# GCN source-row gather: one tile in every second turn moves from the Pool indirect gather to single-row loads on the SP queue

A Trainium2 kernel in raw Bass, reviewed for correctness before it was run.

## The reference

~~~python
import numpy as np
import jax
import jax.numpy as jnp
def _softmax(x, axis=-1):
    return jax.nn.softmax(x, axis=axis)
def _gelu(x):
    return jax.nn.gelu(x, approximate=True)
def _silu(x):
    return jax.nn.silu(x)
def _sigmoid(x):
    return jax.nn.sigmoid(x)
def _layernorm(x, axis=-1, eps=1e-05):
    m = jnp.mean(x, axis=axis, keepdims=True)
    v = jnp.var(x, axis=axis, keepdims=True)
    return (x - m) / jnp.sqrt(v + eps)
def _scatter_add(tgt, idx, src, axis=0):
    return tgt.at[idx].add(src)
def _segment_sum(src, seg, n):
    return jax.ops.segment_sum(src, seg, n)
kernel_name = 'mk_gnn_resnorm_d2_gnn_r16_10d177'
def setup_inputs(seed: int=0):
    np.random.seed(seed)
    _w = jnp.asarray
    def _rec_inputs():
        import jax
        import jax.numpy as jnp
        _gk = jax.random.key(seed)
        x = -0.000202 + 1 * jax.random.normal(jax.random.fold_in(_gk, 1), (6250, 128), jnp.float32)
        _s = jax.random.randint(jax.random.fold_in(_gk, 2), (100000,), 0, 6250, jnp.int32)
        _d = jax.random.randint(jax.random.fold_in(_gk, 3), (100000,), 0, 6250, jnp.int32)
        _loop = jnp.arange(6250, dtype=jnp.int32)
        src = jnp.concatenate([_s, _d, _loop])
        dst = jnp.concatenate([_d, _s, _loop])
        _o = jnp.argsort(dst, stable=True)
        src = src[_o]
        dst = dst[_o]
        edge_type_4 = jax.random.randint(jax.random.fold_in(_gk, 12), (206250,), 0, 4, jnp.int32)
        edge_weight = jax.random.uniform(jax.random.fold_in(_gk, 13), (206250,), jnp.float32, 0.0, 0.999999)
        return (x, src, dst, edge_type_4, edge_weight)
    x, src, dst, edge_type_4, edge_weight = _rec_inputs()
    def _L0_gnn_setup():
        import jax, jax.numpy as jnp
        import numpy as np
        N_TYPES = 4
        NEG_SLOPE = 0.01
        def _conv(x, row, col, edge_type, edge_weight, W, b):
            N = x.shape[0]
            deg = jax.ops.segment_sum(jnp.ones(col.shape[0], dtype=x.dtype), col, num_segments=N)
            deg_inv_sqrt = jnp.where(deg > 0, deg ** (-0.5), jnp.zeros((), x.dtype))
            norm = deg_inv_sqrt[row] * deg_inv_sqrt[col] * edge_weight
            xw = jnp.einsum('ni,tio->tno', x, W)
            x_j = xw[edge_type, col] * norm[:, None]
            out = jax.ops.segment_sum(x_j, row, num_segments=N) + b
            return jax.nn.leaky_relu(out, negative_slope=NEG_SLOPE)
        key = jax.random.key(seed)
        ks = jax.random.split(key, 10)
        N, d, E = (3125, 128, 625000)
        x = jax.random.normal(ks[0], (N, d), dtype=jnp.float32)
        edge_index = jax.random.randint(ks[1], (2, E), 0, N, dtype=jnp.int64 if jax.config.jax_enable_x64 else jnp.int32)
        edge_type = jax.random.randint(ks[2], (E,), 0, N_TYPES)
        edge_attr = jax.random.uniform(ks[3], (E,), dtype=jnp.float32)
        bound = float(np.sqrt(6.0 / (d + d)))
        W1 = jax.random.uniform(ks[4], (N_TYPES, d, d), minval=-bound, maxval=bound, dtype=jnp.float32)
        W2 = jax.random.uniform(ks[5], (N_TYPES, d, d), minval=-bound, maxval=bound, dtype=jnp.float32)
        W3 = jax.random.uniform(ks[6], (N_TYPES, d, d), minval=-bound, maxval=bound, dtype=jnp.float32)
        b1 = jnp.zeros((d,), jnp.float32)
        b2 = jnp.zeros((d,), jnp.float32)
        b3 = jnp.zeros((d,), jnp.float32)
        return {'x': x, 'edge_index': edge_index, 'edge_type': edge_type, 'edge_attr': edge_attr, 'W1': W1, 'b1': b1, 'W2': W2, 'b2': b2, 'W3': W3, 'b3': b3}
    _L0_gnn_all = _L0_gnn_setup()
    _L0_gnn_in = {k: v for k, v in _L0_gnn_all.items() if k in ('W1', 'b1', 'W2', 'b2', 'W3', 'b3')}
    del _L0_gnn_all
    def _L1_gnn_setup():
        import jax, jax.numpy as jnp
        import numpy as np
        N_NODES = 3125
        N_EDGES = 100000
        IN_CH = 128
        OUT_CH = 64
        HEADS = 2
        NEG_SLOPE = 0.2
        key = jax.random.key(seed)
        ks = jax.random.split(key, 8)
        x = jax.random.normal(ks[0], (N_NODES, IN_CH), dtype=jnp.float32)
        edge_index = jax.random.randint(ks[1], (2, N_EDGES), 0, N_NODES, dtype=jnp.int64)
        edge_weight = jax.random.uniform(ks[2], (N_EDGES,), dtype=jnp.float32)
        W = jax.random.normal(ks[3], (IN_CH, HEADS * OUT_CH), dtype=jnp.float32) * (1.0 / np.sqrt(IN_CH))
        att_src = jax.random.normal(ks[4], (HEADS, OUT_CH), dtype=jnp.float32) * (1.0 / np.sqrt(OUT_CH))
        att_dst = jax.random.normal(ks[5], (HEADS, OUT_CH), dtype=jnp.float32) * (1.0 / np.sqrt(OUT_CH))
        bias = jnp.zeros((HEADS * OUT_CH,), dtype=jnp.float32)
        return {'x': x, 'edge_index': edge_index, 'edge_weight': edge_weight, 'W': W, 'att_src': att_src, 'att_dst': att_dst, 'bias': bias}
    _L1_gnn_all = _L1_gnn_setup()
    _L1_gnn_in = {k: v for k, v in _L1_gnn_all.items() if k in ('W', 'att_src', 'att_dst', 'bias')}
    del _L1_gnn_all
    return {'x': x, 'src': src, 'dst': dst, 'edge_type_4': edge_type_4, 'edge_weight': edge_weight, 'L0_gnn_W1': _L0_gnn_in['W1'], 'L0_gnn_b1': _L0_gnn_in['b1'], 'L0_gnn_W2': _L0_gnn_in['W2'], 'L0_gnn_b2': _L0_gnn_in['b2'], 'L0_gnn_W3': _L0_gnn_in['W3'], 'L0_gnn_b3': _L0_gnn_in['b3'], 'L1_gnn_W': _L1_gnn_in['W'], 'L1_gnn_att_src': _L1_gnn_in['att_src'], 'L1_gnn_att_dst': _L1_gnn_in['att_dst'], 'L1_gnn_bias': _L1_gnn_in['bias']}
def reference(x, src, dst, edge_type_4, edge_weight, L0_gnn_W1, L0_gnn_b1, L0_gnn_W2, L0_gnn_b2, L0_gnn_W3, L0_gnn_b3, L1_gnn_W, L1_gnn_att_src, L1_gnn_att_dst, L1_gnn_bias):
    import jax
    import jax.numpy as jnp
    def _L0_gnn_ref(x, edge_index, edge_type, edge_attr, W1, b1, W2, b2, W3, b3):
        import jax, jax.numpy as jnp
        import numpy as np
        N_TYPES = 4
        NEG_SLOPE = 0.01
        def _conv(x, row, col, edge_type, edge_weight, W, b):
            N = x.shape[0]
            deg = jax.ops.segment_sum(jnp.ones(col.shape[0], dtype=x.dtype), col, num_segments=N)
            deg_inv_sqrt = jnp.where(deg > 0, deg ** (-0.5), jnp.zeros((), x.dtype))
            norm = deg_inv_sqrt[row] * deg_inv_sqrt[col] * edge_weight
            xw = jnp.einsum('ni,tio->tno', x, W)
            x_j = xw[edge_type, col] * norm[:, None]
            out = jax.ops.segment_sum(x_j, row, num_segments=N) + b
            return jax.nn.leaky_relu(out, negative_slope=NEG_SLOPE)
        row, col = (edge_index[0], edge_index[1])
        z1 = _conv(x, row, col, edge_type, edge_attr, W1, b1)
        z2 = _conv(z1, row, col, edge_type, edge_attr, W2, b2)
        z3 = _conv(z2, row, col, edge_type, edge_attr, W3, b3)
        return (x + z1 + z2 + z3) / 4
    def _L1_gnn_ref(x, edge_index, edge_weight, W, att_src, att_dst, bias):
        import jax, jax.numpy as jnp
        import numpy as np
        N_NODES = 3125
        N_EDGES = 100000
        IN_CH = 128
        OUT_CH = 64
        HEADS = 2
        NEG_SLOPE = 0.2
        x_masked = x * (x != 0.0).astype(x.dtype)
        n = x.shape[0]
        xp = (x_masked @ W).reshape(n, HEADS, OUT_CH)
        loops = jnp.arange(n, dtype=edge_index.dtype)
        src = jnp.concatenate([edge_index[0], loops])
        dst = jnp.concatenate([edge_index[1], loops])
        a_src = jnp.einsum('nhc,hc->nh', xp, att_src)
        a_dst = jnp.einsum('nhc,hc->nh', xp, att_dst)
        alpha = jax.nn.leaky_relu(a_src[src] + a_dst[dst], NEG_SLOPE)
        m = jax.ops.segment_max(alpha, dst, num_segments=n)
        e = jnp.exp(alpha - m[dst])
        s = jax.ops.segment_sum(e, dst, num_segments=n)
        alpha = e / (s[dst] + 1e-16)
        msg = alpha[:, :, None] * xp[src]
        out = jax.ops.segment_sum(msg, dst, num_segments=n)
        return out.reshape(n, HEADS * OUT_CH) + bias
    edge_index = jnp.stack([src, dst])
    x = _layernorm(x + _L0_gnn_ref(x, edge_index, edge_type_4, edge_weight, L0_gnn_W1, L0_gnn_b1, L0_gnn_W2, L0_gnn_b2, L0_gnn_W3, L0_gnn_b3), axis=-1)
    x = _layernorm(x + _L1_gnn_ref(x, edge_index, edge_weight, L1_gnn_W, L1_gnn_att_src, L1_gnn_att_dst, L1_gnn_bias), axis=-1)
    return x
_drawn_inputs = setup_inputs
def setup_inputs(seed=0):
    import zlib
    import numpy as np
    out = dict(_drawn_inputs(seed))
    spreads = {'L0_gnn_b1': (0.0, 0.486),
     'L0_gnn_b2': (0.0, 2.0),
     'L0_gnn_b3': (0.0, 2.0),
     'L1_gnn_bias': (0.0, 0.1)}
    factors = {'edge_weight': 8.0,
     'L0_gnn_W1': 4.376,
     'L0_gnn_W2': 8.0,
     'L0_gnn_W3': 8.0,
     'L1_gnn_att_src': 3.029,
     'L1_gnn_att_dst': 4.972}
    for name, (base, spread) in spreads.items():
        noise = np.random.default_rng([zlib.crc32(name.encode()), seed]).standard_normal(out[name].shape)
        drawn = base * np.exp(spread * noise) if base else spread * noise
        out[name] = jnp.asarray(drawn.astype(out[name].dtype))
    for name, factor in factors.items():
        out[name] = (out[name] * factor).astype(out[name].dtype)
    return out
~~~

## The kernel before

This version passed the check below.

Parts that the change does not touch are left out, as marked.

~~~python
from contextlib import ExitStack
import concourse.bass as bass
from concourse import mybir
F32, BF16 = mybir.dt.float32, mybir.dt.bfloat16
I32, U32, U16 = mybir.dt.int32, mybir.dt.uint32, mybir.dt.uint16
ALU = mybir.AluOpType
ACT = mybir.ActivationFunctionType
AX = mybir.AxisListType
P = 128
N_NODES, D, N_EDGES, N_TYPES, HEADS = 6250, 128, 206250, 4, 2
HC = D // HEADS
NB = -(-N_NODES // P)
FULL, REST = N_NODES // P, N_NODES % P
PAD_NODE = NB * P
NBINS = NB + 1
COLS = -(-N_EDGES // P)
LAST_COLS = N_EDGES - (P - 1) * COLS
SPAN = 31
HIST = 26
BW = NB + 1
PARTS = 4
MARK = 1 << 13
GROUPS = [slice(g * 8, min((g + 1) * 8, SPAN)) for g in range(4)]
HALVES = [slice(0, 16), slice(16, SPAN)]
EDGES_PAD = P * COLS
BIG = 2.0 ** 100
NO_NODE = -1.0
# ... lines 28 to 37 left out
GAT = Plan(tiles=4, part=1, ring=8)
ROW = HEADS * (HC + 1) + HEADS
GAT_W = ROW + HEADS
C = 7
CHUNKS = [slice(c * C, (c + 1) * C) for c in range(NB // C)]
DIVIDED = [3, 4, 5]
DVE_LAST = 3
# ... lines 45 to 47 left out
SORT = Turns(COLS // SPAN, 4)
CH = 4
CCOLS = COLS // CH
CSPANS = SORT.steps // CH
TURN = SPAN
RING_TURNS = 3
RING = RING_TURNS * TURN
RB = 117
CSTEPS = 4 * RB
SLOT_TILES = CH * CSTEPS
GP = 4
ALL_GROUPS = SLOT_TILES // GP
GRP = Turns(ALL_GROUPS - 3, 9)
ADDS = GRP.steps + 1
DONE_FROM = (3 * CSTEPS + CCOLS) // GP
BATCHES = [range(0, 1)] + [range(n + 1, n + 1 + GP) for n in range(0, NB - 1, GP)]
NBATCH = len(BATCHES)
ROLL = 8
GAT_GROUPS = EDGES_PAD // (GAT.tiles * P)
AHEAD = BW - 2
SUBS = [(0, 7), (8, 15), (16, 23), (24, TURN - 1)]
FOURS = [range(t, min(t + 4, TURN)) for t in range(0, TURN, 4)]
assert len(FOURS) == ROLL
assert CCOLS == CSPANS * TURN and CSTEPS >= CCOLS + BW + 1 and GRP.steps % 3 == 0
assert GP * (DONE_FROM + 1) == 3 * CSTEPS + CCOLS + 1 and DONE_FROM + NBATCH < GRP.steps and NB % GP == 1
class Step:
    def __init__(self, plan, base, i=None):
        self.plan, self.base, self.i = plan, base, i
    def live(self, lag):
        return self.i is not None or 0 <= self.base + lag < self.plan.steps
    def slot(self, lag):
        return (self.base + lag) % self.plan.ring
    def at(self, lag, times=1, plus=0):
        c = (self.base + lag) * times + plus
        return c if self.i is None else self.i * (self.plan.ring * times) + c
    def landed(self, lag, earlier=0, dmas=1):
        c = 16 * dmas * ((self.base + lag) // self.plan.ring + 1 + earlier)
        return c if self.i is None else self.i * (16 * dmas) + c
def run_steps(eng, plan, behind, ahead, body, last=0):
    whole = (plan.steps - ahead - behind - last) // plan.ring
    start, end = behind, behind + whole * plan.ring
    for q in range(-ahead, start):
# ... lines 90 to 105 left out
    def loose(self, ins):
        ins.then_inc(self.sem, 1)
        self.n += 1
        self.eng.wait_ge(self.sem, self.n - 1)
def gnn_kernel(nc, x, src, dst, etype, weight, w1, b1, w2, b2, w3, b3, w_gat, att_src, att_dst,
               bias_gat, out):
    ctx = ExitStack()
    with ctx:
        def sb(name, shape, dt=F32, scope=ctx):
            return scope.enter_context(nc.sbuf_tensor(name, shape, dt))
        def sem(name):
            return ctx.enter_context(nc.semaphore(name))
        gcn_slots = nc.dram_tensor("gcn_slots", [SLOT_TILES * P, PARTS], BF16).ap()
        counted = nc.dram_tensor("counted", [P, 1], F32).ap()
        by_dst = [nc.dram_tensor(f"by_dst_{n}", [EDGES_PAD + GAT.tiles * P, 1], dt).ap()
                  for n, dt in (("src", I32), ("dst", F32))]
        gcn_tables = [nc.dram_tensor(f"gcn_table{n}", [NB * P * N_TYPES, D], F32).ap() for n in range(2)]
        gat_table = nc.dram_tensor("gat_table", [NB * P + 1, ROW], F32).ap()
        iota = sb("iota", [P, P])
        iota_b = sb("iota_b", [P, P], BF16)
        ident = sb("ident", [P, P])
        ident_b = sb("ident_b", [P, P], BF16)
        before_b = sb("before_b", [P, P], BF16)
        ones_b = sb("ones_b", [P, P], BF16)
        before = sb("before", [P, P])
        ones = sb("ones", [P, P])
        zeros = sb("zeros", [P, NBINS], BF16)
        w_all = sb("w_all", [P, 3, N_TYPES * D])
        w_att = sb("w_att", [P, D])
        w_row = sb("w_row", [P, GAT_W])
        first_idx = sb("first_idx", [P, TURN], U32)
        first_sel = sb("first_sel", [RB, TURN])
        pad_row = sb("pad_row", [1, ROW])
        att_tmp = sb("att_tmp", [P, 2, D])
        bias = sb("bias", [P, 4, D])
        att = sb("att", [P, 2, D])
        inv_deg = sb("inv_deg", [P, NB])
# ... lines 143 to 223 left out
        tail.close()
        sort.close()
        loaded = ExitStack()
        sel = sb("sel", [RB, CH * 4, CCOLS], F32, loaded)
        loaded.close()
        acc_all = sb("acc", [P, NB + GP - 1, GAT_W])
        acc = acc_all[:, 0:NB, :]
        loaded = ExitStack()
        tiles = sb("tiles", [RB, CH * 4, P * PARTS], BF16, loaded)
        field = sb("field", [RB, 2, 3, 4 * P], F32, loaded)
        part_u = sb("part_u", [RB, 3, 4 * P], U16, loaded)
        loaded.close()
        z = sb("z", [P, NB, D])
        part_0 = sb("part_0", [RB, P], U16)
        stats = sb("stats", [P, NB, 6])
        mv = sb("mv", [P, NB, 2])
        src_plane = sb("src_plane", [P, GAT_GROUPS * GAT.tiles], I32)
        gcn_scope = ExitStack()
        rec_idx = sb("rec_idx", [P, CH * CCOLS], U32, gcn_scope)
        rec_lo = sb("rec_lo", [P, SLOT_TILES], BF16, gcn_scope)
        rec_w = sb("rec_w", [P, SLOT_TILES], F32, gcn_scope)
        g_rows = sb("g_rows", [P, RING, D], F32, gcn_scope)
        g_hot = sb("g_hot", [P, 3, GP, P], F32, gcn_scope)
        listing = ExitStack()
        row_no = sb("row_no", [65, CSTEPS], F32, listing)
        row_i = sb("row_i", [65, CSTEPS], I32, listing)
        gat_group = sb("gat_group", [1, GAT.groups], F32, listing)
        listing.close()
        g_step = sb("g_step", [P, 3, GP, D], F32, gcn_scope)
        gcn_scope.close()
        T, R = GAT.tiles, GAT.ring
        e_dst = sb("e_dst", [P, R, T])
        a_lo = sb("a_lo", [P, R, T])
        a_roll = sb("a_roll", [P, ROLL, T, ROW])
        a_rows = sb("a_rows", [P, R, T, ROW])
        a_miss = sb("a_miss", [P, 4, T, P], BF16)
        a_hot = sb("a_hot", [P, R, T, P])
# ... lines 261 to 273 left out
        bank = [ctx.enter_context(nc.psum_tensor(f"bank{k}", [P, 512], F32)) for k in range(4)]
        wide = ctx.enter_context(nc.psum_tensor("wide", [P, 2, HEADS, T, P], F32))
# ... lines 276 to 279 left out
        s_plan, s_planned = sem("s_plan"), sem("s_planned")
        s_vals = sem("s_vals")
        s_wide = sem("s_wide")
        s_keys, s_total, s_upto, s_first, s_field = (sem(n) for n in ("s_keys", "s_total", "s_upto", "s_first", "s_field"))
        s_at, s_at2 = sem("s_at"), sem("s_at2")
        s_lower, s_ranked, s_picked, s_pos, s_pos2 = (sem(n) for n in ("s_lower", "s_ranked", "s_picked", "s_pos", "s_pos2"))
        s_val2, s_pv, s_packed, s_sums = sem("s_val2"), sem("s_pv"), sem("s_packed"), sem("s_sums")
        s_turned, s_run, s_wrote = sem("s_turned"), sem("s_run"), sem("s_wrote")
        s_key, s_fewer, s_node = sem("s_key"), sem("s_fewer"), sem("s_node")
        s_count, s_counted, s_list = sem("s_count"), sem("s_counted"), sem("s_list")
        s_tile, s_sel, s_flip = [sem(f"s_tile{c}") for c in range(CH)], sem("s_sel"), sem("s_flip")
        s_idx, s_rec = sem("s_idx"), sem("s_rec")
        s_idx0, s_flip0, s_field0, s_quarter = sem("s_idx0"), sem("s_flip0"), sem("s_field0"), sem("s_quarter")
        s_tiled, s_starts = sem("s_tiled"), sem("s_starts")
        s_gen, s_gend, s_gst, s_gsc = (sem(n) for n in ("s_gen", "s_gend", "s_gst", "s_gsc"))
        s_hot, s_cnt = sem("s_hot"), sem("s_cnt")
        s_sqrt = sem("s_sqrt")
        s_g = [sem(f"s_g{k}") for k in range(len(FOURS))]
        s_land, s_copied, s_ghot, s_gpe, s_gadd = (sem(n) for n in ("s_land", "s_copied", "s_ghot", "s_gpe", "s_gadd"))
        s_z = [sem(f"s_z{l}") for l in range(4)]
        s_tT = sem("s_tT")
        s_tc = sem("s_tc")
        s_tm = sem("s_tm")
        s_tr = sem("s_tr")
        s_tw = [sem(f"s_tw{k}") for k in range(4)]
        s_ln, s_ln2 = sem("s_ln"), sem("s_ln2")
        s_row = sem("s_row")
        s_third, s_added = sem("s_third"), sem("s_added")
        s_den, s_divided = sem("s_den"), sem("s_divided")
        s_one = sem("s_one")
        s_gtw = sem("s_gtw")
        s_el = [sem(f"s_el{k}") for k in range(R)]
        sa = {n: sem(f"sa_{n}") for n in ("lo", "miss", "cand", "T", "hotT", "scale", "node", "p", "msg",
                                          "pv", "add", "max", "m1", "m2", "m3", "m4", "m5", "e1", "e2",
                                          "e3", "part1", "part2", "part3", "part4")}
        s_ag = [sem(f"s_ag{k}") for k in range(R)]
        s_src = sem("s_src")
# ... lines 317 to 327 left out
        def sums_of(j):
            return bank[(2, 3, 5)[j % 3]]
        def spread(ap, shape):
            return ap.to_broadcast(shape)
        def product_bank(b):
# ... lines 333 to 346 left out
        def _(sp):
            def load_edges(name, dram, tile):
                flat = dram.rearrange("(o n) -> o n", o=1)
                for low, high in ((0, P - 16), (P - 16, P - 1)):
                    part = flat[0:1, low * COLS:high * COLS].rearrange("o (p c) -> (o p) c", p=high - low)
                    sp.dma_start(tile[low:high, :], part).then_inc(s_in[name], 16)
                sp.dma_start(tile[P - 1:P, 0:LAST_COLS], flat[0:1, (P - 1) * COLS:]).then_inc(s_in[name], 16)
            sp.wait_ge(s_fill, 4)
            load_edges("dst", dst, dst_i)
# ... lines 356 to 372 left out
            sp.dma_start(dst_next[0:P - 1, :],
                         dst[COLS:].rearrange("(n o) -> n o", o=1)[0:(P - 2) * COLS + 1:COLS, :],
                         allow_slow_non_contiguous=True).then_inc(s_in["next"], 16)
            for n in range(2):
                sp.dma_start(by_dst[n][EDGES_PAD:, 0].rearrange("(p t) -> p t", p=P), pads[n][:, :]
# ... lines 378 to 385 left out
            for n in range(4):
                sp.dma_start(quarters[:, n * SLOT_TILES:(n + 1) * SLOT_TILES], nothing[:, :]
                             ).then_inc(s_pads, 16)
            def write_table(layer, table):
                for b in range(NB):
                    k = b % 4
                    sp.wait_ge(s_tr, layer * NB + b + 1)
                    width = table.shape[1]
                    sp.dma_start(table[b * P:(b + 1) * P, :],
                                 rows[:, k, 0:width]).then_inc(s_tw[k], 16)
            gcn_wide = [t.rearrange("(n t) f -> n (t f)", t=N_TYPES) for t in gcn_tables]
            write_table(0, gcn_wide[0])
            sp.wait_ge(s_paired, 1)
            gcn_tiles = gcn_slots.rearrange("(c k r e) t -> c r k (e t)", c=CH, k=4, e=P)
            sp.dma_start(tiles[:, 0:1, :], gcn_tiles[0][:, 0:1, :]).then_inc(s_quarter, 16)
            sp.wait_ge(s_quarter, 16)
            sp.dma_start(tiles[:, 1:4, :], gcn_tiles[0][:, 1:4, :]).then_inc(s_tile[0], 16)
            sp.wait_ge(s_tile[0], 16)
            for c in range(1, CH):
                sp.dma_start(tiles[:, 4 * c:4 * c + 4, :], gcn_tiles[c]).then_inc(s_tile[c], 16)
            write_table(1, gcn_wide[1])
            groups = by_dst[0][0:EDGES_PAD, 0].rearrange("(n g p t) -> n p g t", n=CSPANS, p=P, t=GAT.tiles)
            planes = src_plane[:, :].rearrange("p (n g t) -> p n g t", n=CSPANS, t=GAT.tiles)
            for n in range(CSPANS):
                sp.dma_start(planes[:, n, :, :], groups[n]).then_inc(s_src, 16)
            write_table(2, gcn_wide[0])
            sp.wait_ge(s_row, 1)
            sp.dma_start(gat_table[NB * P:, :], pad_row[:, :]).then_inc(s_gtw, 16)
            for c, cs in enumerate(CHUNKS):
                sp.wait_ge(s_one, c + 1)
                sp.dma_start(gat_table[0:NB * P, :].rearrange("(b p) w -> p b w", p=P)[:, cs, :], acc[:, cs, 0:ROW]
                             ).then_inc(s_gtw, 16)
            dst_groups = by_dst[1][0:EDGES_PAD, 0].rearrange("(g p t) -> p g t", p=P, t=T)
            def body(q):
                if q.live(2):
                    group = sp.value_load(gat_at[0:1, bass.ds(q.at(2), 1), 0], min_val=0, max_val=GAT_GROUPS - 1)
                    if q.live(2 - R):
                        wait_apart(sp, sa["cand"], q.at(2 - R, 1, 1), s_apart)
                    sp.dma_start(e_dst[:, q.slot(2), :].unsqueeze(1), dst_groups[:, bass.ds(group, 1), :]
                                 ).then_inc(s_el[q.slot(2)], 16)
                if q.live(0):
                    tile = sp.value_load(gat_at[0:1, bass.ds(q.at(0), 1), 0], min_val=0, max_val=GAT_GROUPS - 1)
                    slot = sp.value_load(gat_at[0:1, bass.ds(q.at(0), 1), 1], min_val=0, max_val=ROLL - 1)
                    if q.live(-R):
                        wait_apart(sp, sa["msg"], q.at(-R, 1, 1), s_apart)
                    wait_apart(sp, s_land, tile + (3 * CH * CCOLS + 1), s_apart)
                    sp.dma_start(a_rows[:, q.slot(0), :, :].rearrange("p t k -> p (t k)").unsqueeze(1),
                                 a_roll[:, bass.ds(slot, 1), :, :].rearrange("p g t k -> p g (t k)")
# ... lines 434 to 442 left out
            sp.dma_start(out[FULL * P:, :], xs[0:REST, FULL, :]).then_inc(s_out, 16)
            sp.wait_ge(s_out, 16 * (len(CHUNKS) + 1))
        @block.gpsimd
        def _(pool):
# ... lines 447 to 465 left out
            def body(q):
                if not q.live(0):
                    return
                k = q.slot(0)
                wait_apart(pool, s_run, q.at(0, 1, 1), s_apart)
                wait_apart(pool, s_at2, q.at(0, 1, 1), s_apart)
                if q.live(-1):
                    wait_apart(pool, s_wrote, q.at(-1, 16, 16), s_apart)
                pool.indirect_dma_start(
                    out=gcn_slots, out_offset=bass.IndirectOffsetOnAxis(ap=at_u[:, k:k + 1], axis=0),
                    in_=run[:, k, :], in_offset=None).then_inc(s_wrote, 16)
            pool.wait_ge(s_pads, 96)
            run_steps(pool, SORT, 1, 0, body)
            def place_all(first_op, key, cols, starts_at):
# ... lines 480 to 483 left out
                def done(ins, i=None):
# ... lines 485 to 487 left out
                    count = first_op + n
                    wait_apart(pool, s_gen, count if i is None else i * loop_ops + count, s_apart)
                done(nc.gpsimd.memset(place[:, cols], 0.0))
                done(nc.gpsimd.memset(base[:, 0:1], 0.0))
                done(nc.gpsimd.memset(base[:, 1:2], 0.0))
                before_loop = n
                with pool.Fori(0, BW) as i:
# ... lines 495 to 505 left out
                    pool.dma_start(counted[:, :], got[:, width - 1:width],
                                   allow_slow_non_contiguous=True).then_inc(s_gend, 16)
                    wait_apart(pool, s_gend, i * 32 + (16 + s_gend_from[0]), s_apart)
                    pool.dma_start(others[:, 0, :], counted.rearrange("p o -> (p o)").partition_broadcast(P)
                                   ).then_inc(s_gend, 16)
                    wait_apart(pool, s_gend, i * 32 + (32 + s_gend_from[0]), s_apart)
                    done(nc.gpsimd.tensor_tensor(others[:, 1, :], others[:, 0, :], below[:, :], ALU.mult), i)
                    half = P // 2
# ... lines 514 to 529 left out
            pool.wait_ge(s_pair, 32)
            pool.wait_ge(s_wrote, 16 * SORT.steps)
            fell = pool.value_load(falls_i[0:1, 0:1], min_val=0, max_val=2 * P)
            with pool.If(fell < 1):
                pool.sem_inc(s_paired, 1)
            with pool.Else():
# ... lines 536 to 549 left out
                with pool.Fori(0, COLS // SPAN) as i:
                    at = bass.ds(i * SPAN, SPAN)
                    nc.gpsimd.tensor_copy(at_stage[:, :], place[:, at]).then_inc(s_gst, 1)
                    for n in range(PARTS):
                        nc.gpsimd.tensor_copy(rec_stage[:, :, n].bitcast(U16), vals[:, n, at].bitcast(U16)
                                              ).then_inc(s_gst, 1)
                    wait_apart(pool, s_gst, i * (PARTS + 1) + (PARTS + 1), s_apart)
                    for c in range(SPAN):
                        pool.indirect_dma_start(
                            out=gcn_slots, out_offset=bass.IndirectOffsetOnAxis(ap=at_stage[:, c:c + 1], axis=0),
                            in_=rec_stage[:, c, :], in_offset=None).then_inc(s_gsc, 16)
                    wait_apart(pool, s_gsc, i * (16 * SPAN) + (64 + 16 * SPAN), s_apart)
                place_all(ops, dst_hi[:, :, 0], slice(0, COLS), None)
                with pool.Fori(0, COLS // SPAN) as i:
                    at = bass.ds(i * SPAN, SPAN)
                    nc.gpsimd.tensor_copy(at_stage[:, :], place[:, at]).then_inc(s_gst, 1)
                    for n, tile in enumerate((src_i, dst_f)):
                        nc.gpsimd.tensor_copy(pair_stage[n][:, :], tile[:, at]).then_inc(s_gst, 1)
                    wait_apart(pool, s_gst, i * 3 + ((PARTS + 1) * SORT.steps + 3), s_apart)
                    for n in range(2):
                        for c in range(SPAN):
                            pool.indirect_dma_start(
                                out=by_dst[n], out_offset=bass.IndirectOffsetOnAxis(
                                    ap=at_stage[:, c:c + 1], axis=0),
                                in_=pair_stage[n][:, c:c + 1], in_offset=None,
                            ).then_inc(s_wrote, 16)
                    wait_apart(pool, s_wrote, i * (32 * SPAN) + (16 * SORT.steps + 32 * SPAN), s_apart)
                pool.sem_inc(s_paired, 1)
            def pass_landed(layer, n):
                q, u = divmod(n, len(FOURS))
                tiles_n = len(FOURS[u])
                pool.wait_ge(s_g[u], 16 * tiles_n * (SORT.steps * layer + q + 1))
                pool.sem_inc(s_land, tiles_n)
            for layer in range(3):
                for k in range(4):
                    pool.wait_ge(s_tw[k], 16 * (layer + 1) * len(range(k, NB, 4)))
                if layer:
                    pool.wait_ge(s_copied, layer * GRP.steps)
                for q in range(SORT.steps):
                    c, u = divmod(q, CSPANS)
                    if q == 0 and not layer:
                        pool.wait_ge(s_idx0, 1)
                    if (q == 1 or c and u == 0) and not layer:
                        pool.wait_ge(s_idx, c + 1)
                    for low, high in SUBS:
                        steps = CSTEPS * c + u * TURN + high + 1 - RING + AHEAD
                        if u < RING_TURNS:
                            last = u * TURN + high - RING == -1
                            steps = CSTEPS * c if last else steps - CSTEPS + CCOLS
                        if q >= RING_TURNS:
                            wait_apart(pool, s_copied, layer * GRP.steps - (-steps // GP), s_apart)
                        for t in range(low, high + 1):
                            tile = TURN * q + t
                            at = rec_idx[:, tile:tile + 1] if q else first_idx[:, t:t + 1]
                            pool.indirect_dma_start(
                                out=g_rows[:, tile % RING, :], out_offset=None, in_=gcn_tables[layer % 2],
                                in_offset=bass.IndirectOffsetOnAxis(ap=at, axis=0),
                            ).then_inc(s_g[t // 4], 16)
                            n = q * len(FOURS) + t // 4
                            if t == FOURS[t // 4][-1] and n:
                                pass_landed(layer, n - 1)
                pass_landed(layer, SORT.steps * len(FOURS) - 1)
            for c, cs in enumerate(CHUNKS):
                pool.wait_ge(s_tr, 3 * NB + (c + 1) * C)
                nc.gpsimd.memset(acc_v[:, cs, :, HC:], 1.0).then_inc(s_one, 1)
            pool.wait_ge(s_gtw, 16 * (len(CHUNKS) + 1))
            pool.wait_ge(s_src, 16 * CSPANS)
            def rolled(g):
                return 3 * 16 * SORT.steps * len(FOURS[g % ROLL]) + 16 * T * (g // ROLL + 1)
            for g in range(GAT_GROUPS):
                if g >= ROLL:
                    need = pool.value_load(gat_need[0:1, g - ROLL:g - ROLL + 1], min_val=1, max_val=GAT.steps)
                    wait_apart(pool, sa["cand"], need, s_apart)
                for t in range(T):
                    n = g * T + t
                    pool.indirect_dma_start(
                        out=a_roll[:, g % ROLL, t, :], out_offset=None, in_=gat_table,
                        in_offset=bass.IndirectOffsetOnAxis(ap=src_plane[:, n:n + 1].bitcast(U32), axis=0),
                    ).then_inc(s_g[g % ROLL], 16)
                if g:
                    wait_apart(pool, s_g[(g - 1) % ROLL], rolled(g - 1), s_land)
            wait_apart(pool, s_g[(GAT_GROUPS - 1) % ROLL], rolled(GAT_GROUPS - 1), s_land)
        @block.scalar
        def _(act):
            act.wait_ge(s_const, 2)
            two = [P, COLS, 2]
            act.wait_ge(s_key, 1)
# ... lines 637 to 653 left out
            def span_body(q):
# ... lines 655 to 657 left out
                if of_block(q, -2):
                    b = q.at(-2)
                    act.wait_ge(s_tm, q.at(-2, 1, 1))
                    if of_block(q, -6):
                        act.wait_ge(s_tw[q.slot(-2)], q.landed(-6))
                    nc.scalar.activation(rows[:, q.slot(-2), :], bank[5][:, :], ACT.Copy,
                                         scale=inv_deg[:, bass.ds(b, 1)]).then_inc(s_tr, 1)
                if q.live(2):
                    w = q.slot(2) % 2
                    if q.live(0):
                        act.wait_ge(s_picked, q.at(0, 1, 1))
                    for g, cs in enumerate(GROUPS):
                        act.wait_ge(s_lower, q.at(2, len(GROUPS), g + 1))
                        n = cs.stop - cs.start
                        nc.scalar.copy(ranked[:, w, cs, :].rearrange("p c b -> p (c b)"),
# ... lines 673 to 697 left out
            for c in range(CH):
                steps = slice(c * CSTEPS, (c + 1) * CSTEPS)
                for n, plane in ((1, rec_lo), (2, rec_w)):
                    act.wait_ge(s_flip, 3 * c + n + 1)
                    nc.scalar.copy(plane[:, steps], plane_bank(c, n)[:, 0:CSTEPS]).then_inc(s_rec, 1)
            act.wait_ge(s_rec, 2 * CH)
            act.wait_ge(s_count, 9)
# ... lines 705 to 712 left out
            def scale_rows(layer):
                ahead = []
                def rows_of(n):
                    for b in BATCHES[n]:
                        act.wait_ge(s_tm, (layer + 1) * NB + b + 1)
                        act.wait_ge(s_tw[b % 4], 16 * (tw_before(layer + 1, b % 4) + b // 4))
                        nc.scalar.activation(rows[:, b % 4, :], product_bank(b), ACT.Copy,
                                             scale=inv_deg[:, b:b + 1]).then_inc(s_tr, 1)
# ... lines 721 to 752 left out
                def scale(q, values):
                    j = q.slot(0) % 3
                    *slots, tile = values
                    if q.live(-3) or layer:
                        act.wait_ge(s_gpe, q.at(-3, 1, GRP.steps * layer + 1))
                    act.wait_ge(s_land, tile + (CH * CCOLS * layer + 1))
                    for k in range(GP):
                        last = nc.scalar.activation(g_step[:, j, k, :].unsqueeze(1),
                                                    g_rows[:, bass.ds(slots[k], 1), :],
                                                    ACT.Copy, scale=rec_w[:, bass.ds(q.at(0, GP, k), 1)])
                    last.then_inc(s_copied, 1)
                run_steps(act, GRP, 3, 0, body, NBATCH + 1)
            for layer in range(3):
# ... lines 766 to 813 left out
        def _(pe):
            pe.wait_ge(s_const, 2)
            pe.wait_ge(s_hot, 1)
            nc.tensor.matmul(bank[1][:, 256:256 + BW], lo_hot[:, 0, 0, :], zeros[:, 0:BW],
                             start=True, stop=False).then_inc(s_cnt, 1)
            with pe.Fori(0, COLS // (2 * HIST)) as i:
                for h in range(2):
# ... lines 821 to 824 left out
)
                    last.then_inc(s_cnt, 1)
            nc.tensor.matmul(bank[1][:, 256:256 + BW], lo_hot[:, 0, 0, :], zeros[:, 0:BW],
                             start=False, stop=True).then_inc(s_cnt, 1)
            pe.wait_ge(s_plan, 1)
            nc.tensor.matmul(bank[1][:, 64:64 + NB], ones[:, :], deg_f[:, :], start=True, stop=True
# ... lines 831 to 841 left out
            def start_groups():
                pe.wait_ge(s_plan, 2)
                nc.tensor.matmul(bank[0][0:NB, 500:501], bins[0:1, 7, 0:NB], ones[0:1, 0:1],
                                 start=True, stop=True).then_inc(s_planned, 1)
            def pass_groups():
                pe.wait_ge(s_plan, 3)
                nc.tensor.matmul(bank[0][:, 0:GAT.groups], ones[0:NB, :], passed[:, 0, :], start=True, stop=True)
                nc.tensor.matmul(bank[1][0:1, 0:GAT.groups], ones[0:NB, 0:1], passed[:, 1, :],
                                 start=True, stop=True).then_inc(s_planned, 1)
            def list_steps(numbers):
                for n in numbers:
# ... lines 853 to 873 left out
            def body(q):
# ... lines 875 to 883 left out
                if q.live(2):
                    pe.wait_ge(s_first, q.at(2, 1, 1))
                    for g, cs in enumerate(GROUPS):
                        if q.live(1):
                            pe.wait_ge(s_ranked, q.at(1, len(GROUPS), g + 1))
                        n = cs.stop - cs.start
                        flat = bank[g][:, 0:n * BW]
# ... lines 891 to 922 left out
                if of_block(q, -1):
# ... lines 924 to 926 left out
                    nc.tensor.matmul(bank[5][:, :], nodeT[:, q.slot(-1) % 2, :], w_all[:, 0, :],
                                     start=True, stop=True).then_inc(s_tm, 1)
            run_steps(pe, SORT, 5, 3, body)
            pe.wait_ge(s_ranked, len(GROUPS) * SORT.steps)
            pe.wait_ge(s_count, 3)
            list_steps([0]).then_inc(s_counted, 1)
# ... lines 933 to 938 left out
            list_starts()
            pe.wait_ge(s_run, SORT.steps)
            pe.wait_ge(s_field0, 1)
            nc.tensor.matmul(bank[3][:, 0:TURN], field[:, 0, 0, 0:P], first_sel[:, :], start=True, stop=True
                             ).then_inc(s_flip0, 1)
            list_begun()
            for c in range(CH):
# ... lines 946 to 948 left out
                for n in range(3):
                    use = 3 * c + n
                    ps = plane_bank(c, n)
                    pe.wait_ge(s_field, 2 * c + (2 if n else 1))
                    skip = TURN if use == 0 else 0
                    if use >= 8:
                        before_c, before_n = divmod(use - 8, 3)
                        if before_n == 0:
                            pe.wait_ge(s_idx, before_c + 1)
                        else:
                            pe.wait_ge(s_rec, 2 * before_c + before_n)
# ... lines 960 to 967 left out
            def sum_gcn(layer):
# ... lines 969 to 976 left out
                def products(n):
# ... lines 978 to 981 left out
                    for i, b in enumerate(BATCHES[n]):
                        if b >= 3:
                            pe.wait_ge(s_tr, (layer + 1) * NB + b - 2)
                        nc.tensor.matmul(product_bank(b)[:, 0:weights.shape[1]], nodeT[:, i, :], weights,
                                         start=True, stop=True).then_inc(s_tm, 1)
                def body(q):
                    if not q.live(0):
# ... lines 989 to 1008 left out
                def add_up(q, places):
# ... lines 1010 to 1012 left out
                    nc.tensor.matmul(sums_of(j)[:, :], zeros[0:1, 0:1].to_broadcast([1, P]),
                                     zeros[0:1, 0:1].to_broadcast([1, GP * D]), start=True, stop=False)
                    pe.wait_ge(s_ghot, q.at(0, 1, GRP.steps * layer + 1))
                    pe.wait_ge(s_copied, q.at(0, 1, GRP.steps * layer + 1))
                    for k in range(GP):
                        last = nc.tensor.matmul(sums_of(j)[:, bass.ds(places[k], D)], g_hot[:, j % 3, k, :],
                                                g_step[:, j % 3, k, :], start=False, stop=(k == GP - 1))
                    last.then_inc(s_gpe, 1)
                run_steps(pe, GRP, 3, 0, body, NBATCH + 1)
            pe.wait_ge(s_idx, CH)
            pe.wait_ge(s_rec, 2 * CH)
            for layer in range(3):
                sum_gcn(layer)
            def body(q):
# ... lines 1027 to 1045 left out
                if q.live(2):
# ... lines 1047 to 1049 left out
                    for t in range(T):
                        for k in range(3):
                            last = nc.tensor.matmul(node_ps(j)[:, t * 4:(t + 1) * 4], a_hotT[:, j % 4, t, :],
                                                    a_part[:, j, k, :], start=(k == 0), stop=(k == 2))
                    last.then_inc(sa["node"], 1)
            run_steps(pe, GAT, 2, 5, body)
        @block.vector
        def _(dve):
            V = nc.vector
# ... lines 1059 to 1067 left out
            V.memset(zeros[:, :], 0.0).then_inc(s_fill, 1)
            def pairs(ap, shape):
                return spread(ap.unsqueeze(2), shape)
            def one_hot(out, key, table):
                rows_n, width = out.shape[1], out.shape[2]
                shape = [P, rows_n, width // 2, 2]
# ... lines 1074 to 1162 left out
            def code_rest():
                chain(V.tensor_scalar(codes[:, 3, :], halves[:, :, 0], MARK - 1, MARK, ALU.bitwise_and, ALU.bitwise_or))
                dve.wait_ge(s_in["type"], 48)
                chain(V.tensor_scalar(top, halves[:, :, 0], 3, 7 << 10, ALU.logical_shift_right, ALU.bitwise_and))
            def code_sources():
# ... lines 1168 to 1172 left out
            def body(q):
# ... lines 1174 to 1188 left out
                if q.live(1):
                    dve.wait_ge(s_keys, q.at(1, 1, 1))
                    dve.wait_ge(s_ranked, q.at(1, len(GROUPS), len(GROUPS)))
                    V.tensor_tensor(picked[:, :, :], ranked[:, w1, :, :], hot[:, q.slot(1), :, :], ALU.mult
                                    ).then_inc(s_picked, 1)
# ... lines 1194 to 1241 left out
                if q.live(3):
                    dve.wait_ge(s_upto, q.at(3, 1, 1))
                    if q.live(1):
                        dve.wait_ge(s_lower, q.at(1, len(GROUPS), len(GROUPS)))
                    V.tensor_tensor(starts[:, w3, :], upto[:, w3, :], ps, ALU.subtract).then_inc(s_first, 1)
                    dve.wait_ge(s_at, q.at(3, 2, 1))
# ... lines 1248 to 1250 left out
                    V.scalar_tensor_tensor(at_f[:, k4:k4 + 1], at_f[:, k3:k3 + 1], upto[:, w3, SPAN - 1:],
                                           jump[:, bass.ds(q.at(3), 1)], ALU.add, ALU.add).then_inc(s_at, 1)
                    V.tensor_tensor(most[:, :], most[:, :], upto[:, w3, SPAN - 1:], ALU.max).then_inc(s_at, 1)
                if q.live(0):
# ... lines 1255 to 1270 left out
            dve.sem_inc(s_tiled, 1)
            dve.wait_ge(s_at, 2 * SORT.steps + 1)
            chain(V.tensor_scalar(most[:, :], most[:, :], float(P), None, ALU.is_gt))
            chain(V.tensor_tensor(falls[0:BW, 3:4], falls[0:BW, 3:4], most[:, :], ALU.max))
# ... lines 1275 to 1291 left out
            dve.wait_ge(s_flip0, 1)
            V.tensor_copy(first_idx[:, :], bank[3][:, 0:TURN]).then_inc(s_idx0, 1)
            dve.wait_ge(s_in["w"], 64)
            dve.wait_ge(s_in["bias"], 96)
# ... lines 1296 to 1333 left out
            def keep_idx(c):
                dve.wait_ge(s_flip, 3 * c + 1)
                skip = 0 if c else TURN
                V.tensor_copy(rec_idx[:, c * CCOLS + skip:(c + 1) * CCOLS], plane_bank(c, 0)[:, skip:CCOLS]
                              ).then_inc(s_idx, 1)
            dve.wait_ge(s_counted, 6)
            decode(0)
# ... lines 1341 to 1376 left out
            chain(V.tensor_copy(iota_ps, iota[:, :]))
            def blocks_of(ap):
                _, values = nc.values_load_multi_w_load_instructions(
                    ap, engines=(mybir.EngineType.DVE,), min_val=0, max_val=NB - 1,
                    skip_runtime_bounds_check_because="a count of 1 to NB begun blocks, less one")
                return values
            def layer_gcn(layer):
# ... lines 1384 to 1386 left out
                def hot(q):
                    if q.live(2):
                        j = q.slot(2) % 3
                        if q.live(-1) or layer:
                            dve.wait_ge(s_gpe, q.at(-1, 1, GRP.steps * layer + 1))
                        lo = rec_lo[:, bass.ds(q.at(2, GP), GP)]
                        V.tensor_tensor(g_hot[:, j, :, :], spread(iota_ps.unsqueeze(1), [P, GP, P]),
# ... lines 1394 to 1603 left out
_INS = ["x", "src", "dst", "edge_type_4", "edge_weight", "L0_gnn_W1", "L0_gnn_b1", "L0_gnn_W2",
        "L0_gnn_b2", "L0_gnn_W3", "L0_gnn_b3", "L1_gnn_W", "L1_gnn_att_src", "L1_gnn_att_dst",
        "L1_gnn_bias"]
def kernel(**inputs):
# ... lines 1608 to 1613 left out
    for name in _INS:
        a = _np.ascontiguousarray(inputs[name])
        arrays[f"in_{name}"] = a
        args.append(nc.dram_tensor(f"in_{name}", a.shape, _mybir.dt.from_np(a.dtype),
                                   kind="ExternalInput").ap())
    out = nc.dram_tensor("out_x", (N_NODES, D), F32, kind="ExternalOutput").ap()
# ... lines 1620 to 1623 left out
~~~

## The change

The Pool queue's indirect gathers pace the three GCN layers, so the last tile of every odd turn of a chunk is taken off that queue. SP writes those tiles' row numbers to DRAM, reads each list back onto one partition and loads the numbers into registers. It then fetches the 128 rows with plain DMAs into a double-buffered `staged` tile and moves the tile into its `g_rows` slot. Pool counts the gathers it still issues in `gathered` and waits on `s_moved` before it passes such a tile to the Scalar engine through `s_land`.

~~~diff
--- before.py
+++ after.py
@@ -1,4 +1,5 @@
+import itertools
 from contextlib import ExitStack
 import concourse.bass as bass
 from concourse import mybir
 F32, BF16 = mybir.dt.float32, mybir.dt.bfloat16
@@ -65,10 +66,22 @@
 ROLL = 8
 GAT_GROUPS = EDGES_PAD // (GAT.tiles * P)
 AHEAD = BW - 2
 SUBS = [(0, 7), (8, 15), (16, 23), (24, TURN - 1)]
+BY_ROWS = range(1, CSPANS, 2)
+ROW_LOADS = 16
 FOURS = [range(t, min(t + 4, TURN)) for t in range(0, TURN, 4)]
 assert len(FOURS) == ROLL
+def by_rows(layer, q):
+    c, u = divmod(q, CSPANS)
+    return u in BY_ROWS and (layer or q >= RING_TURNS)
+def ring_free(q, t):
+    c, u = divmod(q, CSPANS)
+    steps = CSTEPS * c + u * TURN + t + 1 - RING + AHEAD
+    if u < RING_TURNS:
+        last = u * TURN + t - RING == -1
+        steps = CSTEPS * c if last else steps - CSTEPS + CCOLS
+    return -(-steps // GP)
 assert CCOLS == CSPANS * TURN and CSTEPS >= CCOLS + BW + 1 and GRP.steps % 3 == 0
 assert GP * (DONE_FROM + 1) == 3 * CSTEPS + CCOLS + 1 and DONE_FROM + NBATCH < GRP.steps and NB % GP == 1
 class Step:
     def __init__(self, plan, base, i=None):
@@ -120,8 +133,9 @@
         by_dst = [nc.dram_tensor(f"by_dst_{n}", [EDGES_PAD + GAT.tiles * P, 1], dt).ap()
                   for n, dt in (("src", I32), ("dst", F32))]
         gcn_tables = [nc.dram_tensor(f"gcn_table{n}", [NB * P * N_TYPES, D], F32).ap() for n in range(2)]
         gat_table = nc.dram_tensor("gat_table", [NB * P + 1, ROW], F32).ap()
+        row_lists = nc.dram_tensor("row_lists", [CH * len(BY_ROWS), P], U32).ap()
         iota = sb("iota", [P, P])
         iota_b = sb("iota_b", [P, P], BF16)
         ident = sb("ident", [P, P])
         ident_b = sb("ident_b", [P, P], BF16)
@@ -238,8 +252,10 @@
         stats = sb("stats", [P, NB, 6])
         mv = sb("mv", [P, NB, 2])
         src_plane = sb("src_plane", [P, GAT_GROUPS * GAT.tiles], I32)
         gcn_scope = ExitStack()
+        row_list = sb("row_list", [1, 2, P], U32, gcn_scope)
+        staged = sb("staged", [P, 2, D], F32, gcn_scope)
         rec_idx = sb("rec_idx", [P, CH * CCOLS], U32, gcn_scope)
         rec_lo = sb("rec_lo", [P, SLOT_TILES], BF16, gcn_scope)
         rec_w = sb("rec_w", [P, SLOT_TILES], F32, gcn_scope)
         g_rows = sb("g_rows", [P, RING, D], F32, gcn_scope)
@@ -294,8 +310,11 @@
         s_gen, s_gend, s_gst, s_gsc = (sem(n) for n in ("s_gen", "s_gend", "s_gst", "s_gsc"))
         s_hot, s_cnt = sem("s_hot"), sem("s_cnt")
         s_sqrt = sem("s_sqrt")
         s_g = [sem(f"s_g{k}") for k in range(len(FOURS))]
+        s_listed, s_called = sem("s_listed"), [sem(f"s_called{k}") for k in range(2)]
+        s_by_row = [sem(f"s_by_row{layer}") for layer in range(3)]
+        s_moved = sem("s_moved")
         s_land, s_copied, s_ghot, s_gpe, s_gadd = (sem(n) for n in ("s_land", "s_copied", "s_ghot", "s_gpe", "s_gadd"))
         s_z = [sem(f"s_z{l}") for l in range(4)]
         s_tT = sem("s_tT")
         s_tc = sem("s_tc")
@@ -402,14 +421,67 @@
             sp.dma_start(tiles[:, 1:4, :], gcn_tiles[0][:, 1:4, :]).then_inc(s_tile[0], 16)
             sp.wait_ge(s_tile[0], 16)
             for c in range(1, CH):
                 sp.dma_start(tiles[:, 4 * c:4 * c + 4, :], gcn_tiles[c]).then_inc(s_tile[c], 16)
+            def list_rows(c):
+                own = slice(c * len(BY_ROWS), (c + 1) * len(BY_ROWS))
+                first = c * CCOLS + BY_ROWS.start * TURN + TURN - 1
+                sp.wait_ge(s_idx, c + 1)
+                sp.dma_start(row_lists[own, :].rearrange("m e -> e m"),
+                             rec_idx[:, first:(c + 1) * CCOLS:BY_ROWS.step * TURN],
+                             allow_slow_non_contiguous=True).then_inc(s_listed, 16)
+                sp.wait_ge(s_listed, 16 * (c + 1))
+            called, moved = 0, 0
+            def call_list(q):
+                nonlocal called
+                c, u = divmod(q, CSPANS)
+                n = c * len(BY_ROWS) + BY_ROWS.index(u)
+                sp.dma_start(row_list[:, called % 2, :], row_lists[n:n + 1, :]).then_inc(s_called[called % 2], 16)
+                called += 1
+            def fetch_rows(layer):
+                nonlocal moved
+                table = gcn_tables[layer % 2]
+                own = [q for q in range(SORT.steps) if by_rows(layer, q)]
+                if not layer:
+                    list_rows(0)
+                call_list(own[0])
+                for k in range(4):
+                    sp.wait_ge(s_tw[k], 16 * (layer + 1) * len(range(k, NB, 4)))
+                if layer:
+                    sp.wait_ge(s_copied, layer * GRP.steps)
+                for n, q in enumerate(own):
+                    w = moved % 2
+                    sp.wait_ge(s_called[w], 16 * (moved // 2 + 1))
+                    if n + 1 < len(own):
+                        c = own[n + 1] // CSPANS
+                        if not layer and c > q // CSPANS:
+                            list_rows(c)
+                        call_list(own[n + 1])
+                    for first in range(0, P, ROW_LOADS):
+                        _, listed = nc.values_load_multi_w_load_instructions(
+                            row_list[0:1, w, first:first + ROW_LOADS],
+                            engines=(mybir.EngineType.SP,), min_val=0, max_val=NB * P * N_TYPES - 1,
+                            skip_runtime_bounds_check_because="a node of 13 bits times four and its type")
+                        for p, at in enumerate(listed, first):
+                            sp.dma_start(staged[p:p + 1, w, :], table[bass.ds(at, 1), :]
+                                         ).then_inc(s_by_row[layer], 16)
+                    sp.wait_ge(s_by_row[layer], 16 * P * (n + 1))
+                    if q >= RING_TURNS:
+                        sp.wait_ge(s_copied, layer * GRP.steps + ring_free(q, TURN - 1))
+                    if moved:
+                        sp.wait_ge(s_moved, 16 * moved)
+                    sp.dma_start(g_rows[:, (TURN * q + TURN - 1) % RING, :], staged[:, w, :]
+                                 ).then_inc(s_moved, 16)
+                    moved += 1
+            fetch_rows(0)
             write_table(1, gcn_wide[1])
             groups = by_dst[0][0:EDGES_PAD, 0].rearrange("(n g p t) -> n p g t", n=CSPANS, p=P, t=GAT.tiles)
             planes = src_plane[:, :].rearrange("p (n g t) -> p n g t", n=CSPANS, t=GAT.tiles)
             for n in range(CSPANS):
                 sp.dma_start(planes[:, n, :, :], groups[n]).then_inc(s_src, 16)
+            fetch_rows(1)
             write_table(2, gcn_wide[0])
+            fetch_rows(2)
             sp.wait_ge(s_row, 1)
             sp.dma_start(gat_table[NB * P:, :], pad_row[:, :]).then_inc(s_gtw, 16)
             for c, cs in enumerate(CHUNKS):
                 sp.wait_ge(s_one, c + 1)
@@ -576,11 +648,14 @@
                     wait_apart(pool, s_wrote, i * (32 * SPAN) + (16 * SORT.steps + 32 * SPAN), s_apart)
                 pool.sem_inc(s_paired, 1)
             def pass_landed(layer, n):
                 q, u = divmod(n, len(FOURS))
-                tiles_n = len(FOURS[u])
-                pool.wait_ge(s_g[u], 16 * tiles_n * (SORT.steps * layer + q + 1))
-                pool.sem_inc(s_land, tiles_n)
+                pool.wait_ge(s_g[u], 16 * gathered[u])
+                if u == len(FOURS) - 1 and by_rows(layer, q):
+                    pool.wait_ge(s_moved, 16 * sum(by_rows(*at) for at in itertools.product(
+                        range(3), range(SORT.steps)) if at <= (layer, q)))
+                pool.sem_inc(s_land, len(FOURS[u]))
+            gathered = [0] * len(FOURS)
             for layer in range(3):
                 for k in range(4):
                     pool.wait_ge(s_tw[k], 16 * (layer + 1) * len(range(k, NB, 4)))
                 if layer:
@@ -591,21 +666,19 @@
                         pool.wait_ge(s_idx0, 1)
                     if (q == 1 or c and u == 0) and not layer:
                         pool.wait_ge(s_idx, c + 1)
                     for low, high in SUBS:
-                        steps = CSTEPS * c + u * TURN + high + 1 - RING + AHEAD
-                        if u < RING_TURNS:
-                            last = u * TURN + high - RING == -1
-                            steps = CSTEPS * c if last else steps - CSTEPS + CCOLS
                         if q >= RING_TURNS:
-                            wait_apart(pool, s_copied, layer * GRP.steps - (-steps // GP), s_apart)
+                            wait_apart(pool, s_copied, layer * GRP.steps + ring_free(q, high), s_apart)
                         for t in range(low, high + 1):
                             tile = TURN * q + t
                             at = rec_idx[:, tile:tile + 1] if q else first_idx[:, t:t + 1]
-                            pool.indirect_dma_start(
-                                out=g_rows[:, tile % RING, :], out_offset=None, in_=gcn_tables[layer % 2],
-                                in_offset=bass.IndirectOffsetOnAxis(ap=at, axis=0),
-                            ).then_inc(s_g[t // 4], 16)
+                            if t < TURN - 1 or not by_rows(layer, q):
+                                pool.indirect_dma_start(
+                                    out=g_rows[:, tile % RING, :], out_offset=None, in_=gcn_tables[layer % 2],
+                                    in_offset=bass.IndirectOffsetOnAxis(ap=at, axis=0),
+                                ).then_inc(s_g[t // 4], 16)
+                                gathered[t // 4] += 1
                             n = q * len(FOURS) + t // 4
                             if t == FOURS[t // 4][-1] and n:
                                 pass_landed(layer, n - 1)
                 pass_landed(layer, SORT.steps * len(FOURS) - 1)
@@ -614,9 +687,9 @@
                 nc.gpsimd.memset(acc_v[:, cs, :, HC:], 1.0).then_inc(s_one, 1)
             pool.wait_ge(s_gtw, 16 * (len(CHUNKS) + 1))
             pool.wait_ge(s_src, 16 * CSPANS)
             def rolled(g):
-                return 3 * 16 * SORT.steps * len(FOURS[g % ROLL]) + 16 * T * (g // ROLL + 1)
+                return 16 * gathered[g % ROLL] + 16 * T * (g // ROLL + 1)
             for g in range(GAT_GROUPS):
                 if g >= ROLL:
                     need = pool.value_load(gat_need[0:1, g - ROLL:g - ROLL + 1], min_val=1, max_val=GAT.steps)
                     wait_apart(pool, sa["cand"], need, s_apart)
~~~

## The check

The check is the build for the chip, then a run in the instruction-level simulator with its race detector on. The run must end, and the outputs must be finite and agree with the reference within bounds. The ways it can end:

A. it passes
B. a data race: two accesses to the same memory (SBUF, PSUM or DRAM) that nothing orders, a PSUM bank conflict among them
C. a semaphore race: a wait that different increments can meet, or an increment or clear that is not ordered with a wait and can change what the wait sees
D. deadlock or hang: instructions wait on each other for ever, whether the build finds the cycle, the simulator stops, or the run times out
E. NaN or inf turns up in an output or on the way
F. wrong values: finite, but they differ from the reference by more than the check allows
G. a read of memory that was never written or still holds another tile's data, or an access out of bounds
H. the build refuses the kernel: no space, an operand or instruction that the hardware rules do not allow, or a check of the builder such as low-precision accumulation
I. the chip stops the program with an error

## The review, before the run

Constants: COLS = 1612, SORT.steps = 52, CSPANS = 13, RING = 93, GRP.steps = 465. `BY_ROWS` is {1, 3, 5, 7, 9, 11}. Layer 0 skips q = 1, so SP moves 23 + 24 + 24 = 71 tiles and `s_moved` can reach 71 * 16 = 1136.

**Lists.** `list_rows(c)` takes columns 403c + 61, 123, ..., 371, which are the last columns of the six odd turns. It waits for `s_idx` and then for its own `s_listed`. `row_list` alternates by `called % 2`, with one semaphore per half. A half is overwritten only after SP has loaded its values and waited for the row DMAs that use them. Safe if the register load counts as finished in SP order.

**`staged`.** Half w was last read by move m-2. Iteration m-1 waited for `s_moved` at 16 * (m-1) before issuing its own move, so that read is over. Safe.

**`s_by_row`.** 128 DMAs share one semaphore, but the only wait is for the full sum. The maximum per layer is 24 * 128 * 16 = 49152. Safe.

**`g_rows` slot.** `ring_free(q, TURN - 1)` equals the old expression at high = 30. SP waits for it on `s_copied`, and for `layer * GRP.steps` at each layer's start. The Scalar engine reads only after `s_land`. Ordered both ways.

**Tables.** SP waits for all four `s_tw` counts before a fetch. The next write to a table follows the fetches in SP order.

**SP order in layers 0 and 1.** The last moved tile has q = 50, and `ring_free(50, 30)` = ceil(1731 / 4) = 433. That is below DONE_FROM = 451, so `fetch_rows` ends before `write_table` of the next layer is needed. No cycle there.

**`gathered`.** `pass_landed(n - 1)` reads it before that four is used again, so the `s_g` counts match. `rolled` uses the final totals. `s_land` still rises by 1612 per layer.

**`s_moved` on Pool.** This place deserves the least trust. The count is `16 * sum(by_rows(*at) ...)`, and `by_rows` returns `u in BY_ROWS and (layer or q >= RING_TURNS)`. That expression is used as a truth value elsewhere, but here it is summed.

In Python, `True and (layer or ...)` gives `layer` itself when `layer` is nonzero. Layer 0 contributes True and layer 1 contributes 1, so both count correctly. Layer 2 contributes 2 per tile.

- Layer 1, last: 23 + 24 = 47 moves, correct.
- Layer 2, q = 1: the sum is 23 + 24 + 2 = 49, so Pool waits for 784. SP's move of this tile brings `s_moved` to 48 * 16 = 768.
- Layer 2, q = 50: the sum is 47 + 48 = 95, so the wait is for 1520 against a lifetime supply of 1136.

The last wait can never be met, and the first one already closes a cycle. Pool sits in `pass_landed` for tiles 59 to 61 of layer 2, with `s_land` at 3224 + 59. The 49th move is q = 3, and SP first waits for `s_copied` at 930 + `ring_free(3, 30)` = 930 + 20.

The 20th group covers slots 76 to 79. At about eight tiles per node block in a chunk, these slots hold tiles near 70. The Scalar engine's `act.wait_ge(s_land, tile + (CH * CCOLS * layer + 1))` therefore needs about 3224 + 71. Pool waits for SP, SP for Scalar, and Scalar for Pool.

**Before that point.** The 2 KiB added at the head of `gcn_scope` shift the aliased buffers, and the hidden sort-phase layout cannot be checked in full. `row_list` and `staged` are written only after `s_paired` and `s_idx`. No earlier race or build refusal was found in the visible lines.

Chances: A 2%, B 4%, C 1%, D 89%, E 0%, F 1%, G 1%, H 2%, I 0%.

Forecast: D

## The result

The version deadlocked.

~~~text
DeadlockException: Deadlock detected!
simulate(): machine quiescent with 5 timeline(s) still parked — deadlock:
  core 0 I-112859: parked on SemWait { wait: SyncWait { sync_type: semaphore, id: 183, ant_name: Some("s_gpe"), wait_mode: sem_ge_reg, wait_value: None, wait_reg: Some("DVE_tmp_112805") }, receive_overhead_ns: 11 }
  core 0 I-125519: parked on SemWait { wait: SyncWait { sync_type: semaphore, id: 180, ant_name: Some("s_land"), wait_mode: sem_ge_reg, wait_value: None, wait_reg: Some("Activation_tmp_101501") }, receive_overhead_ns: 4 }
  core 0 I-125977: parked on SemWait { wait: SyncWait { sync_type: semaphore, id: 181, ant_name: Some("s_copied"), wait_mode: sem_ge_reg, wait_value: None, wait_reg: Some("PE_tmp_108619") }, receive_overhead_ns: 12 }
  core 0 I-45018: parked on SemWait { wait: SyncWait { sync_type: semaphore, id: 181, ant_name: Some("s_copied"), wait_mode: sem_ge_imm, wait_value: Some(950), wait_reg: None }, receive_overhead_ns: 0 }
  core 0 I-79898: parked on SemWait { wait: SyncWait { sync_type: semaphore, id: 179, ant_name: Some("s_moved"), wait_mode: sem_ge_imm, wait_value: Some(784), wait_reg: None }, receive_overhead_ns: 8 }
  Core 0: ACT waits for PL, PL waits for SP, SP waits for ACT.
  The program has branches, so an instruction said to be still to come may never run.
  Core 0: ACT is stuck at I-125519 (FusedRegOps, just before kernel.py:833): s_land (Sem180) is 3283 and must be >= 3285. PL I-79898 (EventSemaphore, just before kernel.py:676) would add 3, but PL is stuck at it; 803 more instructions would add to it.
  Core 0: PL is stuck at I-79898 (EventSemaphore, just before kernel.py:676): s_moved (Sem179) is 768 and must be >= 784. SP I-45019 (DMACopy, kernel.py:472) would add 16, but comes 1 instruction after I-45018, where SP is stuck; 22 more instructions would add to it.
  Core 0: SP is stuck at I-45018 (EventSemaphore, just before kernel.py:472): s_copied (Sem181) is 946 and must be >= 950. ACT I-101187 (Activation, kernel.py:833) adds 1 on each pass of its loop, and ACT is stuck in that loop at I-125519; 29 more instructions would add to it.
  Core 0: DVE is stuck at I-112859 (RegisterAlu, just before kernel.py:1479): s_gpe (Sem183) is 946 and must be >= 947. PE I-108456 (Matmult, kernel.py:1091) adds 1 on each pass of its loop, and PE is stuck in that loop at I-125977; 29 more instructions would add to it.
[cut]
~~~

## The repair

A later version passed the same check. Against the failing version:

~~~diff
--- before.py
+++ after.py
@@ -67,19 +67,19 @@
 GAT_GROUPS = EDGES_PAD // (GAT.tiles * P)
 AHEAD = BW - 2
 SUBS = [(0, 7), (8, 15), (16, 23), (24, TURN - 1)]
 BY_ROWS = range(1, CSPANS, 2)
 ROW_LOADS = 16
 FOURS = [range(t, min(t + 4, TURN)) for t in range(0, TURN, 4)]
 assert len(FOURS) == ROLL
 def by_rows(layer, q):
     c, u = divmod(q, CSPANS)
-    return u in BY_ROWS and (layer or q >= RING_TURNS)
+    return u in BY_ROWS and (layer > 0 or q >= RING_TURNS)
 def ring_free(q, t):
     c, u = divmod(q, CSPANS)
     steps = CSTEPS * c + u * TURN + t + 1 - RING + AHEAD
     if u < RING_TURNS:
         last = u * TURN + t - RING == -1
         steps = CSTEPS * c if last else steps - CSTEPS + CCOLS
     return -(-steps // GP)
 assert CCOLS == CSPANS * TURN and CSTEPS >= CCOLS + BW + 1 and GRP.steps % 3 == 0
 assert GP * (DONE_FROM + 1) == 3 * CSTEPS + CCOLS + 1 and DONE_FROM + NBATCH < GRP.steps and NB % GP == 1
~~~

## Why

**The fault.** The helper ends with `return u in BY_ROWS and (layer or q >= RING_TURNS)`. In Python, `or` returns an operand, so for a chosen turn the helper returns True in layer 0, 1 in layer 1 and 2 in layer 2. As a condition each of these is right. `pass_landed`, however, adds them up in `16 * sum(by_rows(*at) ...)` and uses the total as the semaphore count for `s_moved`.

**The counts.** SP moves 23 tiles in layer 0 and 24 in each later layer, and each move adds 16. Layers 0 and 1 are counted correctly, up to 47 moves or 752. The first chosen turn of layer 2 is q = 1.
- The sum is 23 + 24 + 2 = 49, so Pool waits for 784.
- SP's move of that very tile is the 48th and leaves `s_moved` at 768.

The tool prints both numbers. SP makes 71 moves in all, which is 1136. The message agrees, since one pending move plus "22 more instructions" is 23, and 71 - 48 = 23. The last wait of layer 2 would ask for 47 + 48 = 95 moves, or 1520, which no ordering of the engines can supply.

**The order of events.** All three positions are in layer 2.
- Pool has issued the first four gathers of turn 2 and called `pass_landed` for the last group of turn 1. It has passed 31 + 28 = 59 tiles, so `s_land` is 2 * 1612 + 59 = 3283. The increment it is about to make is 3, for tiles 59 to 61, and it comes after the wait for 784.
- SP has moved the tile of turn 1 and is at turn 3, the 49th move. Before that move it waits on `s_copied` for `layer * GRP.steps + ring_free(q, TURN - 1)`. This is 930 + ceil(79 / 4) = 950. The DMA that would raise `s_moved` to 784 comes after this wait.
- Scalar has copied 946 - 930 = 16 groups of the layer. The next group needs `s_land` at 3285, which by `tile + (CH * CCOLS * layer + 1)` is tile 60. The increment of `s_copied` comes after that wait.

So Pool waits for SP's move of turn 3, SP waits for four more groups from Scalar, and Scalar waits for a tile that Pool holds back. The move that Pool really needed, that of turn 1, was already counted in the 768. TensorE waits on `s_copied` and VectorE on `s_gpe`; both are downstream of the cycle.

**The repair.** The one changed line is `return u in BY_ROWS and (layer > 0 or q >= RING_TURNS)`. The helper now returns a bool in every layer, so the sum counts tiles. The first layer 2 wait becomes 48 * 16 = 768, which the move of turn 1 meets, and the last becomes 1136, which the last move meets.

This is a cure. Pool still waits for exactly the moves up to the tile that it passes, so the ordering between SP's DMA and Scalar's read is kept. The other uses of `by_rows`, namely SP's list `own`, the choice of gather and the `if` in `pass_landed`, test only its truth and behave as before. Nothing else in the repair differs.

**Not settled.** The run stopped at the first excess wait, so the later ones are arithmetic only (not run). How the slot plan assigns tiles to groups is not printed. That the next group needs tile 60 comes from the message and the wait expression.

## On a chip

A chip would hang too: Pool's last wait on `s_moved` asks for 1520 where the code can raise it only to 1136, so no timing can meet it. This rests on the code; the Trainium skill's "Debugging Trainium Hangs" lists an unsatisfiable semaphore wait among the causes of a hang, and says an execute that outlives its limit returns `NRT_TIMEOUT` or status 1204. No chip run is shown.

## The review in hindsight

The review named the cause and the right letter. The deciding step was to ask what the helper returns rather than whether it is true: "`True and (layer or ...)` gives `layer` itself when `layer` is nonzero." It then set the sum against the supply. Its 784, 768 and 3224 + 59 all appear in the tool's message, and 930 + 20 is the 950 that SP waits for.

One link was weaker than the rest. "At about eight tiles per node block in a chunk, these slots hold tiles near 70" is an estimate, from which the review took the 20th group to need about 3224 + 71. The run shows Scalar parked earlier, after 16 groups of the layer and at tile 60, so it does not test the estimate for the 20th. The cycle is the same, and the verdict did not hang on the estimate, because 1520 against 1136 already made the last wait impossible.

## What to carry to other kernels

When a semaphore count is computed in Python from a predicate, check the predicate's value as well as its truth, because `a or b` and `a and b` return an operand. Evaluate the wait for the first and last trip of every layer, and compare the last one with the total that all the increments in the program add. Here the value happened to be right in layers 0 and 1, so of the three layers' counts only those of layer 2 are wrong.
